# A change to a kernel

A Trainium2 kernel in raw Bass. Each change is traced through the code before it is run; then its result is given, and at the end why.

## The inputs

From the reference program:

~~~python
kernel_name = 'mk_prb_d1_jaxref_r8_2837e1'
~~~

The reference program's inputs, by name, type and shape:

~~~text
L0_attn_hidden_states: float32 [8, 512, 128]
L0_attn_Wq: float32 [128, 128]
L0_attn_bq: float32 [128]
L0_attn_Wk: float32 [128, 128]
L0_attn_bk: float32 [128]
L0_attn_Wv: float32 [128, 128]
L0_attn_bv: float32 [128]
L0_attn_Wo: float32 [128, 128]
L0_attn_bo: float32 [128]
L0_attn_Wpk: float32 [128, 128]
L0_attn_bpk: float32 [128]
L0_attn_Wpq: float32 [128, 128]
L0_attn_bpq: float32 [128]
L0_attn_rel_emb: float32 [64, 128]
L0_attn_ln_g: float32 [128]
L0_attn_ln_b: float32 [128]
L0_ffn_router_w: float32 [8, 128]
L0_ffn_w1_w: float32 [8, 512, 128]
L0_ffn_w1_b: float32 [8, 512]
L0_ffn_w2_w: float32 [8, 128, 512]
L0_ffn_w2_b: float32 [8, 128]
L0_ffn_wg_w: float32 [8, 512, 128]
L0_ffn_wg_b: float32 [8, 512]
~~~

## The kernel

This version passes the check below. Parts that the changes do not touch are left out, as marked.

~~~python
from contextlib import ExitStack
import numpy as np
import concourse.bass as bass
from concourse import mybir
F32 = mybir.dt.float32
BF16 = mybir.dt.bfloat16
F32R = mybir.dt.float32r
ALU = mybir.AluOpType
ACT = mybir.ActivationFunctionType
AX = mybir.AxisListType.X
P = 128
B, S, H = 8, 512, 128
NH, HD = 16, 8
NT = S // P
SPAN = 32
NPOS = 2 * SPAN
E, F = 8, 512
NF = F // P
WCOLS = 3 * E * F
EPS = 1e-5
SCALE = 1.0 / float(np.sqrt(np.float32(HD * 3)))
SEQ_A = (0, 0, 1, 1, 0, 2)
SEQ_B = (0, 1, 0, 1, 2, 0)
KR = len(SEQ_A) * HD
REC_ROWS = KR + 3
REC_Q, REC_K63, REC_K0, REC_K = 0, 1, 2, 3
BLK = 64
BAND_HI = 57
BAND_LO = 64
NB = BAND_HI + BAND_LO + 1
TAIL = 2 * BLK - 1 - BAND_LO
WROW = NB + TAIL
PITCH = 264
WIN = 3 * BLK
QOFF = BAND_LO - BAND_HI
KSTART = QOFF + TAIL
BW = S + 2 * BLK
GH = 4
NG = B * NH // GH
LAG = 3
# ... lines 41 to 48 left out
def constants():
    rows = bucket_rows()
    at = lambda delta: rows[delta + S - 1]
    assert all(at(d) == NPOS - 1 for d in range(BAND_HI + 1, S)) and all(at(-d) == 0 for d in range(BAND_LO, S))
    pick_k = np.zeros((NPOS, NB + 2), np.float32)
    pick_q = np.zeros((NPOS, NB + 2), np.float32)
    for t in range(NB):
        pick_k[at(BAND_HI - t), t] += 1
        pick_q[at(t - BAND_LO), t] += 1
    pick_k[NPOS - 1, :NB] -= 1
    pick_q[NPOS - 1, :NB] -= 1
# ... lines 60 to 63 left out
    before = np.broadcast_to(np.tril(np.ones((E, E), np.float32), -1).reshape(1, E * E), (P, E * E))
    return {"ident": np.eye(P, dtype=np.float32), "pick_k": pick_k, "pick_q": pick_q,
            "headmask": headmask, "before": np.ascontiguousarray(before)}
def chain(eng, sem, base, total):
    count = [0]
    def step(ins, wait=True):
        count[0] += 1
        assert count[0] <= total
        ins.then_inc(sem, 1)
        if wait:
            eng.wait_ge(sem, base + count[0])
    return step
def wait_apart(eng, passed, *waits):
    for sem, value in waits:
        eng.wait_ge(sem, value)
    eng.sem_inc(passed, 1)
def build(nc, a):
    with ExitStack() as top:
        dram = lambda name, shape, dt=F32: nc.dram_tensor(name, shape, dt, kind="Internal").ap()
# ... lines 83 to 92 left out
        sb_top = lambda name, shape, dt=F32: top.enter_context(nc.sbuf_tensor(name, shape, dt))
        ident = sb_top("ident_sb", [P, P])
        with ExitStack() as upto_experts:
            weights = upto_experts.enter_context(nc.sbuf_tensor("weights", [P, 2, WCOLS], F32R))
            setup_and_project(nc, a, scratch, ident, weights)
            experts(nc, a, scratch, weights)
        attention(nc, scratch, ident)
        output(nc, a, scratch, ident)
def setup_and_project(nc, a, scratch, ident, weights):
    rec, tab = scratch["rec"], scratch["tab"]
    with ExitStack() as ctx:
        sb = lambda name, shape, dt=F32: ctx.enter_context(nc.sbuf_tensor("a_" + name, shape, dt))
        psb = lambda name: ctx.enter_context(nc.psum_tensor("a_ps_" + name, [P, S], F32))
        sem = lambda name: ctx.enter_context(nc.semaphore("a_" + name))
# ... lines 107 to 111 left out
        before = sb("before", [P, E * E])
# ... lines 113 to 133 left out
        X = sb("X", [P, 4, S])
        XR = sb("XR", [P, 4, S])
        XP = [sb(f"XP{i}", [P, 3, 4, S], BF16) for i in range(2)]
        far = sb("far", [2 * NH, S])
        farr = sb("farr", [2 * NH, S])
        farp = [sb(f"farp{i}", [2 * NH, 3, S], BF16) for i in range(2)]
# ... lines 140 to 162 left out
        sch, passed = sem("sch"), sem("passed")
        loads = [(ident[:, :], a["ident"]), (router[:, :], a["router_t"]), (before[:, :], a["before"]),
                 (headmask[:, :], a["headmask"]), (rel[:, :], a["rel_emb"])]
        loads += [(w[n][:, :], a[n]) for n in names]
# ... lines 167 to 169 left out
        NLOAD = 16 * len(loads)
        n_init = 2 * GH + 2
        n_tab = 2 * 6
        STORES = 12 + 2 + 1 + 1
        def sequences(eng, body):
            for side in range(2):
                body(side, side, True, False)
            with eng.Fori(1, B // 2 - 1) as u:
                for side in range(2):
                    body(u * 2 + side, side, False, False)
            for side in range(2):
                body(B - 2 + side, side, False, True)
        def so_far(b, side, each):
            return (b - side) * (each // 2) + each
        def free(eng, b, side, first):
            if not first:
                eng.wait_ge(stored[side], so_far(b, side, 16 * STORES) - 16 * STORES)
        block = ctx.enter_context(nc.Block())
        @block.sync
        def _(sp):
            for dst, src in loads:
                sp.dma_start(dst, src).then_inc(loaded, 16)
            for side in range(2):
                sp.dma_start(x[side][:, :, :], a["x"][side].rearrange("(t p) c -> p t c", p=P)).then_inc(xloaded[side], 16)
            sp.wait_ge(ones_ready, 2)
            for slot in range(GH):
                for term in range(2):
                    dst = scratch["skew"][slot, term].rearrange("(t p c) -> p t c", t=NT, p=P)
                    sp.dma_start(dst, zeros[:, :].rearrange("p (t c) -> p t c", t=NT)).then_inc(inited, 16)
            for o in (REC_Q, REC_K):
                sp.dma_start(rec[:, KR:REC_ROWS, o * S:(o + 1) * S],
                             ones[:, :].rearrange("p (r s) -> p r s", r=3)).then_inc(inited, 16)
            sp.wait_ge(tables, 5)
            for g in range(6):
                for o, seq in ((0, SEQ_B), (1, SEQ_A)):
                    sp.dma_start(tab.rearrange("h (g d) c -> g h d c", d=HD)[g, :, :, o * NB:(o + 1) * NB],
                                 tabp[:, seq[g], o, :]).then_inc(inited, 16)
            def load(b, side):
                sp.dma_start(x[side][:, :, :], a["x"][bass.ds(b, 1)].rearrange("o (t p) c -> p (o t) c", p=P)
                             ).then_inc(xloaded[side], 16)
            def store(b, side, first, last):
                rec_b = rec[bass.ds(b * NH, NH)]
                done = stored[side]
                XP_, farp_ = XP[side], farp[side]
                wait_apart(sp, passed, (xnt_ready, b + 1))
                if not last:
                    load(b + 2, side)
                sp.dma_start(scratch["xnt"][bass.ds(b, 1)].rearrange("o p s -> (o p) s"), xnt[side][:, :]).then_inc(xstored[side], 16)
                wait_apart(sp, passed, (val_ready, b + 1))
                sp.dma_start(scratch["val"][bass.ds(b, 1)].rearrange("o p c -> (o p) c"),
                             val[side][:, :, :, :].rearrange("p h t d -> p (h t d)")).then_inc(done, 16)
                wait_apart(sp, passed, (gts_ready, b + 1))
                sp.dma_start(scratch["gate"][:, bass.ds(b * S, S)].rearrange("e (t k) -> t e k", t=NT),
                             gts[side][:, :]).then_inc(done, 16)
                wait_apart(sp, passed, (flow, b + 1))
                for f in range(2):
                    sp.dma_start(rec_b[:, KR:KR + 3, (1 + f) * S:(2 + f) * S],
                                 farp_[f * NH:(f + 1) * NH, :, :]).then_inc(done, 16)
                wait_apart(sp, passed, (low, b + 1))
                for g in range(6):
                    rows = slice(g * HD, (g + 1) * HD)
                    sp.dma_start(rec_b[:, rows, 0:S], XP_[:, SEQ_A[g], 0, :]).then_inc(done, 16)
                    sp.dma_start(rec_b[:, rows, S:4 * S],
                                 XP_[:, SEQ_B[g], 1:4, :].rearrange("p o s -> p (o s)")).then_inc(done, 16)
            sequences(sp, store)
            for side in range(2):
                sp.wait_ge(stored[side], B // 2 * 16 * STORES)
                sp.wait_ge(xstored[side], B // 2 * 16)
            sp.wait_ge(inited, 16 * (n_init + n_tab))
        @block.gpsimd
        def _(pool):
            nc.gpsimd.memset(ones[:, :], 1.0).then_inc(ones_ready, 1)
            nc.gpsimd.memset(zeros[:, :], 0.0).then_inc(ones_ready, 1)
            nc.gpsimd.memset(expo[:, :], -0.5).then_inc(ones_ready, 1)
            pool.wait_ge(ones_ready, 3)
            pool.wait_ge(srstd_in, 1)
            nc.gpsimd.tensor_tensor(r0[0:NPOS, 0:1], vv[0:NPOS, 0:1], expo[0:NPOS, 0:1], ALU.pow).then_inc(srstd_out, 1)
            def load_weights(n):
                pool.dma_start(raw[n % 2][:, :], a["weights"][:, n * (WCOLS // B):(n + 1) * (WCOLS // B)]).then_inc(raw_in[n % 2], 16)
            load_weights(0)
            load_weights(1)
            for b in range(B):
                pool.wait_ge(rstd_in, b + 1)
                nc.gpsimd.tensor_tensor(r0[:, :], vv[:, :], expo[:, :], ALU.pow).then_inc(rstd_out, 1)
                piece = slice(b * (WCOLS // B), (b + 1) * (WCOLS // B))
                pool.wait_ge(raw_in[b % 2], 16 * (b // 2 + 1))
                nc.gpsimd.tensor_copy(weights[:, 0, piece], raw[b % 2][:, :]).then_inc(w_high, 1)
                pool.wait_ge(w_high, b + 1)
                nc.gpsimd.tensor_tensor(weights[:, 1, piece], raw[b % 2][:, :], weights[:, 0, piece], ALU.subtract).then_inc(w_low, 1)
                pool.wait_ge(w_low, b + 1)
                if b + 2 < B:
                    load_weights(b + 2)
        @block.tensor
        def _(pe):
            pe.wait_ge(loaded, NLOAD)
            pe.wait_ge(re_ready, 1)
            nc.tensor.transpose(ps_x[:, 0:NPOS], re[:, :], ident[0:NPOS, 0:NPOS]).then_inc(ret_ps, 1)
            pe.wait_ge(ret_ready, 1)
            nc.tensor.matmul(ps_q[0:NPOS, 0:H], ret[:, :], w["Wpk"][:, :], start=True, stop=True)
            nc.tensor.matmul(ps_k[0:NPOS, 0:H], ret[:, :], w["Wpq"][:, :], start=True, stop=True).then_inc(pos_ps, 1)
            pe.wait_ge(pos_ready, 1)
            nc.tensor.matmul(ps_v[:, 0:NB + 2], pos[:, 0, :], pick["pick_k"][:, :], start=True, stop=True)
            nc.tensor.matmul(ps_l[:, 0:NB + 2], pos[:, 1, :], pick["pick_q"][:, :], start=True, stop=True).then_inc(tab_ps, 1)
            pe.wait_ge(tables, 5)
            def flip(b):
                pe.wait_ge(xn_ready, b + 1)
                for t in range(NT):
                    ins = nc.tensor.transpose(ps_x[:, t * P:(t + 1) * P], xn[:, t, :], ident[:, :])
                ins.then_inc(xnt_ps, 1)
            def project(b, side, first, last):
                pe.wait_ge(xnt_ready, b + 1)
                for t in range(NT):
                    tok = xnt[side][:, t * P:(t + 1) * P]
                    nc.tensor.matmul(ps_l[:, t * E:(t + 1) * E], tok, router[:, :], start=True, stop=True)
                    ins = nc.tensor.matmul(ps_v[:, t * H:(t + 1) * H], tok, w["Wv"][:, :], start=True, stop=True)
                ins.then_inc(vl_ps, 1)
                if not (isinstance(b, int) and b == 0):
                    pe.wait_ge(X_ready, b)
                nc.tensor.matmul(ps_k[:, :], w["Wk"][:, :], xnt[side][:, :], start=True, stop=True)
                nc.tensor.matmul(ps_q[:, :], w["Wq"][:, :], xnt[side][:, :], start=True, stop=True).then_inc(qk_ps, 1)
                pe.wait_ge(k_ready, b + 1)
                nc.tensor.matmul(ps_w[0:2 * NH, :], wfar[:, :, :].rearrange("p f h -> p (f h)"), X[:, REC_K, :],
                                 start=True, stop=True).then_inc(far_ps, 1)
                if not (last and side == 1):
                    flip(b + 1)
                pe.wait_ge(gt_ready, b + 1)
                nc.tensor.transpose(ps_g[0:NT * E, 0:P], gt[:, :, :].rearrange("p t e -> p (t e)"),
                                    ident[:, :]).then_inc(gt_ps, 1)
            flip(0)
            sequences(pe, project)
        @block.scalar
        def _(act):
            act.wait_ge(ret_ps, 1)
            nc.scalar.activation(ret[:, :], ps_x[:, 0:NPOS], ACT.Copy).then_inc(ret_ready, 1)
            act.wait_ge(tables, 5)
            def take_transposed(b, side):
                act.wait_ge(xnt_ps, b + 1)
                nc.scalar.activation(xnt[side][:, :], ps_x[:, :], ACT.Copy).then_inc(xnt_ready, 1)
            def split(b, side, first, last):
                free(act, b, side, first)
                act.wait_ge(lg_ready, b + 1)
                nc.scalar.activation(ex[:, :, :], lg[:, :, :], ACT.Exp).then_inc(ex_ready, 1)
                act.wait_ge(qk_ps, b + 1)
                nc.scalar.activation(X[:, REC_K, :], ps_k[:, :], ACT.Identity, bias=col["bk"][:, :]).then_inc(k_ready, 1)
                nc.scalar.activation(X[:, REC_Q, :], ps_q[:, :], ACT.Identity, bias=col["bq"][:, :])
                nc.scalar.activation(X[:, REC_K63, :], ps_k[:, :], ACT.Identity, bias=bk63[:, :])
                nc.scalar.activation(X[:, REC_K0, :], ps_k[:, :], ACT.Identity, bias=bk0[:, :]).then_inc(X_ready, 1)
                act.wait_ge(X_ready, b + 1)
                nc.scalar.activation(XP[side][:, 0], X[:, :, :], ACT.Copy).then_inc(high, 1)
                act.wait_ge(far_ps, b + 1)
                nc.scalar.activation(far[:, :], ps_w[0:2 * NH, :], ACT.Copy).then_inc(far_out, 1)
                act.wait_ge(far_out, b + 1)
                nc.scalar.activation(farp[side][:, 0, :], far[:, :], ACT.Copy).then_inc(fhigh, 1)
                if not (last and side == 1):
                    if not (isinstance(b, int) and b == 0):
                        act.wait_ge(xstored[1 - side], so_far(b + 1, 1 - side, 16) - 16)
                    take_transposed(b + 1, 1 - side)
                act.wait_ge(rest, b + 1)
                nc.scalar.activation(XP[side][:, 1], XR[:, :, :], ACT.Copy).then_inc(middle, 1)
                act.wait_ge(frest, b + 1)
                nc.scalar.activation(farp[side][:, 1, :], farr[:, :], ACT.Copy).then_inc(fmiddle, 1)
                act.wait_ge(gt_ps, b + 1)
                nc.scalar.activation(gts[side][:, :], ps_g[0:NT * E, 0:P], ACT.Copy).then_inc(gts_ready, 1)
            take_transposed(0, 0)
            sequences(act, split)
        @block.vector
        def _(dve):
            def rstd(step, rows, cols, sent, returned, back):
                v, y, t1, t2, out = (m[0:rows, 0:cols] for m in (vv, r0, r1, r2, rs))
                dve.wait_ge(returned, back)
                step(nc.vector.tensor_tensor(t1, y, y, ALU.mult))
                step(nc.vector.tensor_tensor(t2, t1, v, ALU.mult))
                step(nc.vector.tensor_scalar(t1, t2, -0.5, 1.5, ALU.mult, ALU.add))
                step(nc.vector.tensor_tensor(out, t1, y, ALU.mult))
# ... lines 344 to 369 left out
            L_LN, L_GATES = 2 * NT + 4, 8
            def normalise(b, side):
# ... lines 372 to 374 left out
                for t in range(NT):
                    step(nc.vector.bn_stats(st[:, t, :], x_[:, t, :]), wait=False)
                wait_apart(dve, passed, (lch, b * L_LN + NT))
                for t in range(NT):
# ... lines 379 to 381 left out
                for t in range(NT):
                    ins = nc.vector.tensor_scalar(xn[:, t, :], x_[:, t, :], mv[:, t, 0:1], rs[:, t:t + 1],
                                                  ALU.subtract, ALU.mult)
                ins.then_inc(xn_ready, 1)
            def gates_and_split(b, side, first, last):
                step = chain(dve, dch, b * L_GATES, L_GATES)
# ... lines 388 to 414 left out
                dve.wait_ge(fhigh, b + 1)
                nc.vector.tensor_tensor(farr[:, :], far[:, :], farp[side][:, 0, :], ALU.subtract).then_inc(frest, 1)
                dve.wait_ge(middle, b + 1)
                nc.vector.tensor_tensor(XP[side][:, 2], XR[:, :, :], XP[side][:, 1], ALU.subtract).then_inc(low, 1)
# ... lines 419 to 422 left out
def experts(nc, a, scratch, weights):
    with ExitStack() as ctx:
        sb = lambda name, shape, dt=F32: ctx.enter_context(nc.sbuf_tensor("m_" + name, shape, dt))
        psb = lambda name: ctx.enter_context(nc.psum_tensor("m_ps_" + name, [P, S], F32))
        sem = lambda name: ctx.enter_context(nc.semaphore("m_" + name))
        DEEP = 3
# ... lines 429 to 452 left out
        PASSES = ((0, 0), (0, 1), (1, 0))
        block = ctx.enter_context(nc.Block())
        K = E * NF
        KK, EE = 2 * K, 2 * E
        SPLIT_AT = (8, K + 8)
        def where(k):
            return k // K, k // NF % E, k % NF
        def after(u, k, by):
            return (u, k + by) if k + by < KK else (u + 1, k + by - KK)
        def turns(eng, body):
            with eng.Fori(0, B // 2 - 1) as u:
                body(u, False)
            body(B // 2 - 1, True)
        def reused(eng, sem, value):
            if not isinstance(value, int) or value > 0:
                eng.wait_ge(sem, value)
        @block.sync
        def _(sp):
            def load(b, side, between=()):
                sp.dma_start(xnt[side][:, :], scratch["xnt"][bass.ds(b, 1)].rearrange("o p s -> (o p) s")).then_inc(x_in[side], 16)
                for dst, src in between:
                    sp.dma_start(dst, src).then_inc(loaded, 16)
                sp.dma_start(gate[side][:, :, :], scratch["gate"][:, bass.ds(b * S, S)].unsqueeze(0).to_broadcast([P, E, S])
                             ).then_inc(gate_in[side], 16)
            def store(b, side):
                wait_apart(sp, passed, (summed, (b + 1) * E))
                sp.dma_start(scratch["yt"][bass.ds(b, 1)].rearrange("o p s -> (o p) s"), acc[side][:, :]).then_inc(ys[side], 16)
            load(0, 0, loads)
            load(1, 1)
            with sp.Fori(0, B // 2 - 1) as u:
                for side in range(2):
                    store(u * 2 + side, side)
                    load(u * 2 + side + 2, side)
            for side in range(2):
                store(B - 2 + side, side)
                sp.wait_ge(ys[side], 16 * (B // 2))
        @block.tensor
        def _(pe):
            def product(out, left, right, first=True, last=True):
                for n, (p, q) in enumerate(PASSES):
                    ins = nc.tensor.matmul(out, left[p], right[q], start=first and n == 0, stop=last and n == len(PASSES) - 1)
                return ins
            def up(u, k):
                side, e, f = where(k)
                at = slice(e * F + f * P, e * F + (f + 1) * P)
                x = [xp[side][:, p, :] for p in range(2)]
                if k % K == 0:
                    pe.wait_ge(x_low, u * 2 + side + 1)
                reused(pe, ge_ready, u * KK + k - 1)
                product(ps_g[k % 2][:, :], [wg[:, p, at] for p in range(2)], x).then_inc(g_ready, 1)
                reused(pe, h_ready, u * KK + k - 1)
                product(ps_u[k % 2][:, :], [w1[:, p, at] for p in range(2)], x).then_inc(u_ready, 1)
            def down(u, k):
                side, e, f = where(k)
                at = slice((e * NF + f) * H, (e * NF + f + 1) * H)
                if f == 0 and k >= 2 * NF:
                    pe.wait_ge(part_ready, u * EE + k // NF - 1)
                pe.wait_ge(h_low, u * KK + k + 1)
                product(ps_y[e % 2][:, :], [w2[:, p, at] for p in range(2)], [hp[:, k % (DEEP + 1), p, :] for p in range(2)],
                        f == 0, f == NF - 1).then_inc(h_used, 1)
            for k in range(DEEP):
                up(0, k)
            def body(u, last):
                for k in range(KK):
                    down(u, k)
                    if not last or k + DEEP < KK:
                        up(*after(u, k, DEEP))
            turns(pe, body)
        @block.scalar
        def _(act):
            act.wait_ge(loaded, 16 * len(loads))
            def split(u, side):
                act.wait_ge(x_in[side], (u + 1) * 16)
                nc.scalar.activation(xp[side][:, 0, :], xnt[side][:, :], ACT.Copy).then_inc(x_high, 1)
            def high(u, k):
                act.wait_ge(h_ready, u * KK + k + 1)
                if k > DEEP:
                    act.wait_ge(h_used, u * KK + k - DEEP)
                nc.scalar.activation(hp[:, k % (DEEP + 1), 0, :], h[:, k % 2, :], ACT.Copy).then_inc(h_high, 1)
            def gelu(u, k):
                side, e, f = where(k)
                act.wait_ge(g_ready, u * KK + k + 1)
                if k != 1:
                    reused(act, h_ready, u * KK + k - 1)
                nc.scalar.activation(ge[:, k % 2, :], ps_g[k % 2][:, :], ACT.Gelu, bias=bg[:, e, f:f + 1]).then_inc(ge_ready, 1)
            split(0, 0)
            gelu(0, 0)
            def body(u, last):
                for k in range(KK):
                    if k == SPLIT_AT[0]:
                        split(u, 1)
                    if k == SPLIT_AT[1] and not last:
                        split(u + 1, 0)
                    high(u, k)
                    if not last or k + 1 < KK:
                        gelu(*after(u, k, 1))
                if not last:
                    act.wait_ge(h_used, (u + 1) * KK - DEEP)
            turns(act, body)
        @block.vector
        def _(dve):
            dve.wait_ge(loaded, 16 * len(loads))
            def split(u, side):
                dve.wait_ge(x_high, u * 2 + side + 1)
                nc.vector.tensor_tensor(xp[side][:, 1, :], xnt[side][:, :], xp[side][:, 0, :], ALU.subtract).then_inc(x_low, 1)
            def low(u, k):
                dve.wait_ge(h_high, u * KK + k + 1)
                nc.vector.tensor_tensor(hp[:, k % (DEEP + 1), 1, :], h[:, k % 2, :], hp[:, k % (DEEP + 1), 0, :],
                                        ALU.subtract).then_inc(h_low, 1)
            def hidden(u, k):
                side, e, f = where(k)
                dve.wait_ge(ge_ready, u * KK + k + 1)
                dve.wait_ge(u_ready, u * KK + k + 1)
                if k != 1:
                    reused(dve, h_low, u * KK + k - 1)
                nc.vector.scalar_tensor_tensor(out=h[:, k % 2, :], in0=ps_u[k % 2][:, :], scalar=b1[:, e, f:f + 1],
                                               in1=ge[:, k % 2, :], op0=ALU.add, op1=ALU.mult).then_inc(h_ready, 1)
            def gated(u, n):
                side, d = divmod(n, E)
                dve.wait_ge(h_used, u * KK + (n + 1) * NF)
                if d == 0:
                    dve.wait_ge(gate_in[side], (u + 1) * 16)
                    dve.wait_ge(acc_set, u * 2 + side + 1)
                if d >= 2:
                    dve.wait_ge(summed, u * EE + n - 1)
                nc.vector.scalar_tensor_tensor(out=part[:, d % 2, :], in0=ps_y[d % 2][:, :], scalar=b2[:, d:d + 1],
                                               in1=gate[side][:, d, :], op0=ALU.add, op1=ALU.mult).then_inc(part_ready, 1)
            split(0, 0)
            hidden(0, 0)
            def body(u, last):
                for k in range(KK):
                    if k == SPLIT_AT[0]:
                        split(u, 1)
                    if k == SPLIT_AT[1] and not last:
                        split(u + 1, 0)
                    low(u, k)
                    if not last or k + 1 < KK:
                        hidden(*after(u, k, 1))
                    if (k + 1) % NF == NF - 1 and k + 1 >= NF:
                        gated(u, (k + 1) // NF - 1)
                gated(u, EE - 1)
            turns(dve, body)
        @block.gpsimd
        def _(pool):
            nc.gpsimd.memset(zero[:, :], 0.0).then_inc(zeroed, 1)
            pool.wait_ge(zeroed, 1)
            pool.wait_ge(loaded, 16 * len(loads))
            def add_up(b, side):
                nc.gpsimd.tensor_scalar(acc[side][:, :], zero[:, :], bo[:, :], None, ALU.add).then_inc(acc_set, 1)
                pool.wait_ge(acc_set, b + 1)
                for e in range(E):
                    pool.wait_ge(part_ready, b * E + e + 1)
                    nc.gpsimd.tensor_tensor(acc[side][:, :], acc[side][:, :], part[:, e % 2, :], ALU.add).then_inc(summed, 1)
                    pool.wait_ge(summed, b * E + e + 1)
            for side in range(2):
                add_up(side, side)
            with pool.Fori(1, B // 2) as u:
                for side in range(2):
                    wait_apart(pool, passed, (ys[side], u * 16))
                    add_up(u * 2 + side, side)
def attention(nc, scratch, ident):
    rec, tab, skew = scratch["rec"], scratch["tab"], scratch["skew"]
    with ExitStack() as ctx:
        sb = lambda name, shape, dt=F32: ctx.enter_context(nc.sbuf_tensor("c_" + name, shape, dt))
        psb = lambda name: ctx.enter_context(nc.psum_tensor("c_ps_" + name, [P, S], F32))
        sem = lambda name: ctx.enter_context(nc.semaphore("c_" + name))
        recs = [sb(f"rec{i}", [REC_ROWS, GH, 4 * S], BF16) for i in range(2)]
        tabs = [sb(f"tab{i}", [KR, GH, 2 * NB], BF16) for i in range(2)]
        terms = [sb(f"terms{i}", [P, 2, NT, WROW]) for i in range(2)]
        wide = [sb(f"wide{j}", [P, 2, NT, BW]) for j in range(GH)]
        prob = sb("prob", [P, 4, S])
        probt = [sb(f"probt{i}", [P, GH, NT, S]) for i in range(2)]
        low = sb("low", [P, 16])
        rsum = sb("rsum", [P, GH, NT])
        rinv = [sb(f"rinv{i}", [P, GH, NT]) for i in range(2)]
        vin = sb("vin", [P, GH * NT, HD])
        vz = sb("vz", [P, GH * NT, 32])
        osb = sb("osb", [P, S])
        cout = sb("cout", [P, NT, GH * HD])
        ps_c, ps_o = psb("c"), psb("o")
        ps_s = [psb(f"s{i}") for i in range(4)]
        ps_t = [psb(f"t{i}") for i in range(2)]
        rec_in = [sem(f"rec_in{i}") for i in range(2)]
        rk_in = [sem(f"rk_in{i}") for i in range(2)]
        skew_out = [sem(f"skew_out{j}") for j in range(GH)]
        skew_in = [sem(f"skew_in{j}") for j in range(GH)]
        cleared, corners, v_in, v_ready, ctx_out = (sem(n) for n in ("cleared", "corners", "v_in", "v_ready", "ctx_out"))
        cq_ps, ck_ps, cq_sb, ck_sb, tails = sem("cq_ps"), sem("ck_ps"), sem("cq_sb"), sem("ck_sb"), sem("tails")
        s_ready, m_ready, p_ready, t_ready = sem("s_ready"), sem("m_ready"), sem("p_ready"), sem("t_ready")
        evac = {"dve": sem("evac_dve"), "act": sem("evac_act")}
        pv_done, o_sb, o_t, c_ready = sem("pv_done"), sem("o_sb"), sem("o_t"), sem("c_ready")
        r_ready, passed = sem("r_ready"), sem("passed")
        TILES = GH * NT
        on_dve = [t for t in range(TILES) if t % NT == 1]
        on_act = [t for t in range(TILES) if t not in on_dve]
        terms_at = lambda j: 2 if j == 0 else 1
        PV_AT = (3, 5, 7, 9)
        OUT_AT, FLIP_AT, NORM_AT = 11, 13, 14
        def evacuated(eng, g, t):
            who, mine = ("dve", on_dve) if t in on_dve else ("act", on_act)
            eng.wait_ge(evac[who], g * len(mine) + mine.index(t) + 1)
        def after(G):
            return G[0] + 1, 1 - G[1]
        def before(G):
            return G[0] - 1, 1 - G[1]
        def back(G, t, by):
            return (G, t - by) if t >= by else (before(G), t - by + TILES)
        def ahead(G, j, by):
            return (G, j + by) if j + by < GH else (after(G), j + by - GH)
        def groups(eng, run):
            run((0, 0), True, False)
            run((1, 1), False, False)
            with eng.Fori(1, NG // 2 - 1) as u:
                run((u * 2, 0), False, False)
                run((u * 2 + 1, 1), False, False)
            run((NG - 2, 0), False, False)
            run((NG - 1, 1), False, True)
        def reused(eng, sem, value):
            if not isinstance(value, int) or value > 0:
                eng.wait_ge(sem, value)
        block = ctx.enter_context(nc.Block())
        @block.sync
        def _(sp):
            def load_rec(G):
                g, side = G
                mine = rec[bass.ds(g * GH, GH)].rearrange("h r c -> r h c")
                into = recs[side]
                hg = g % (NH // GH)
                sp.dma_start(tabs[side][:, :, :], tab[bass.ds(hg * GH, GH)].rearrange("h r c -> r h c")).then_inc(rec_in[side], 16)
                sp.dma_start(into[:, :, 0:S], mine[:, :, 0:S]).then_inc(rec_in[side], 16)
                sp.dma_start(into[0:KR, :, 3 * S:4 * S], mine[0:KR, :, 3 * S:4 * S]).then_inc(rec_in[side], 16)
                sp.dma_start(into[:, :, S:3 * S], mine[:, :, S:3 * S]).then_inc(rk_in[side], 16)
            def read_skew(G, j, fresh=False):
                g = G[0]
                if not fresh:
                    wait_apart(sp, passed, (s_ready, (g - 1) * TILES + (j + 1) * NT))
                    wait_apart(sp, passed, (m_ready, (g - 1) * TILES + (j + 1) * NT))
                wait_apart(sp, passed, (skew_out[j], (g + 1) * 32))
                for half in range(2):
                    for term in range(2):
                        flat = skew[j, term]
                        src = bass.AP(flat.tensor, flat.offset + half * BLK * PITCH + term * KSTART,
                                      [[PITCH, BLK], [P * PITCH, NT], [1, WIN]])
                        whole = wide[j][half * BLK:(half + 1) * BLK, term, :, :]
                        dst = bass.AP(whole.tensor, whole.offset + half * BLK,
                                      [list(whole.ap[0]), [BW + P, NT], [1, WIN]])
                        sp.dma_start(dst, src).then_inc(skew_in[j], 16)
            def load_v(G):
                g = G[0]
                b, hg = g // (NH // GH), g % (NH // GH)
                sp.dma_start(vin[:, :, :], scratch["val"][bass.ds(b, 1), :, bass.ds(hg * (GH * NT * HD), GH * NT * HD)]
                             .rearrange("o p (c d) -> (o p) c d", d=HD)).then_inc(v_in, 16)
            def store_ctx(g):
                b, hg = g // (NH // GH), g % (NH // GH)
                dst = scratch["ctx"][bass.ds(b, 1), :, bass.ds(hg * (GH * HD), GH * HD)]
                sp.wait_ge(c_ready, g + 1)
                sp.dma_start(dst.rearrange("o (t p) c -> p (o t) c", p=P), cout[:, :, :]).then_inc(ctx_out, 16)
            load_rec((0, 0))
            load_rec((1, 1))
            sp.wait_ge(corners, GH)
            for j in range(3):
                sp.wait_ge(cleared, j + 1)
                read_skew((0, 0), j, True)
            def run(G, first, last):
                g = G[0]
                for j in range(GH):
                    if j == GH - 1 and not (isinstance(g, int) and g >= NG - 2):
                        wait_apart(sp, passed, (s_ready, (g + 1) * TILES))
                        load_rec(after(after(G)))
                    if not last or j + 3 < GH:
                        if first and j == 0:
                            sp.wait_ge(cleared, GH)
                        read_skew(*ahead(G, j, 3), fresh=first and j == 0)
                    if j == 1:
                        if not first:
                            wait_apart(sp, passed, (v_ready, g + 1))
                        load_v(G)
                    if j == 3 and not first:
                        store_ctx(g - 1)
            groups(sp, run)
            store_ctx(NG - 1)
            sp.wait_ge(ctx_out, 16 * NG)
        @block.gpsimd
        def _(pool):
            for m in wide:
                for i in range(NT):
                    nc.gpsimd.memset(m[:, 1, i, i * P:i * P + BLK], 0.0)
                    ins = nc.gpsimd.memset(m[:, 1, i, i * P + WIN:i * P + WIN + BLK], 0.0)
                ins.then_inc(corners, 1)
            nc.gpsimd.memset(vz[:, :, :], 0.0).then_inc(v_ready, 1)
            pool.wait_ge(v_ready, 1)
            def tail(G, j):
                n = G[0] * GH + j
                m = terms[j % 2]
                wait_apart(pool, passed, (cq_sb, n + 1))
                nc.gpsimd.tensor_copy(m[:, 0, :, NB:WROW], m[:, 0, :, NB - 1:NB].to_broadcast([P, NT, TAIL])).then_inc(tails, 1)
                wait_apart(pool, passed, (ck_sb, n + 1))
                nc.gpsimd.tensor_copy(m[:, 1, :, 0:TAIL], m[:, 1, :, TAIL:TAIL + 1].to_broadcast([P, NT, TAIL])).then_inc(tails, 1)
            def write_skew(G, j, fresh=False):
                g = G[0]
                wait_apart(pool, passed, (tails, (g * GH + j + 1) * 2))
                if not fresh:
                    wait_apart(pool, passed, (skew_in[j], g * 64))
                for half in range(2):
                    flat = skew[j, 0]
                    dst = bass.AP(flat.tensor, flat.offset + half * BLK * PITCH + QOFF,
                                  [[PITCH + 1, BLK], [P * PITCH, 2 * NT], [1, WROW]])
                    rows = slice(half * BLK, (half + 1) * BLK)
                    pool.dma_start(dst, terms[j % 2][rows, :, :, :].rearrange("p a t c -> p (a t) c")).then_inc(skew_out[j], 16)
            for j in range(GH):
                tail((0, 0), j)
                write_skew((0, 0), j, True)
            def run(G, first, last):
                g = G[0]
                for j in range(GH):
                    if j == 3:
                        wait_apart(pool, passed, (v_in, (g + 1) * 16), *([] if first else [(pv_done, g)]))
                        nc.gpsimd.tensor_copy(vz[:, :, 0:HD], vin[:, :, :]).then_inc(v_ready, 1)
                    if not last:
                        tail(after(G), j)
                        write_skew(after(G), j)
            groups(pool, run)
        @block.tensor
        def _(pe):
            def content_terms(G, j, first_ever=False):
                g, side = G
                if not first_ever:
                    pe.wait_ge(ck_sb, g * GH + j)
                if j == 0:
                    pe.wait_ge(rec_in[side], (g - side) * 24 + 48)
                for i in range(NT):
                    last = nc.tensor.matmul(ps_c[:, i * NB:(i + 1) * NB], recs[side][0:KR, j, i * P:(i + 1) * P],
                                            tabs[side][:, j, 0:NB], start=True, stop=True)
                last.then_inc(cq_ps, 1)
            def key_terms(G, j):
                g, side = G
                pe.wait_ge(cq_sb, g * GH + j + 1)
                for i in range(NT):
                    last = nc.tensor.matmul(ps_c[:, i * NB:(i + 1) * NB], recs[side][0:KR, j, 3 * S + i * P:3 * S + (i + 1) * P],
                                            tabs[side][:, j, NB:2 * NB], start=True, stop=True)
                last.then_inc(ck_ps, 1)
            def scores(G, t, reuse):
                j, i = divmod(t, NT)
                g, side = G
                r, k = recs[side][:, j, :], wide[j]
                if reuse:
                    (gp, _), tp = back(G, t, 4)
                    pe.wait_ge(p_ready, gp * TILES + tp + 1)
                if i == 0:
                    if j == 0:
                        pe.wait_ge(rk_in[side], (g - side) * 8 + 16)
                    pe.wait_ge(skew_in[j], (g + 1) * 64)
                out = ps_s[t % 4]
                q = r[:, i * P:(i + 1) * P]
                edge = (i + 1) * P
                far = edge + BLK
                at = BLK + i * P
                nc.tensor.matmul(out[:, 0:edge], q, r[:, S:S + edge], start=True, stop=False, skip_group_check=True)
                if i < NT - 1:
                    nc.tensor.matmul(out[0:BLK, edge:far], q[:, 0:BLK], r[:, 2 * S + edge:2 * S + far],
                                     start=False, stop=False, skip_group_check=True)
                    nc.tensor.matmul(out[BLK:P, edge:far], q[:, BLK:P], r[:, S + edge:S + far],
                                     start=False, stop=False, skip_group_check=True)
                    nc.tensor.matmul(out[:, far:S], q, r[:, 2 * S + far:3 * S], start=False, stop=False, skip_group_check=True)
                    nc.tensor.matmul(out[BLK:P, edge:far], k[:, 1, i + 1, at + BLK:at + P], ident[:, 0:BLK],
                                     start=False, stop=False, skip_group_check=True)
                if i > 0:
                    nc.tensor.matmul(out[0:BLK, i * P - BLK:i * P], k[:, 1, i - 1, at:at + BLK],
                                     ident[:, BLK:P], start=False, stop=False, skip_group_check=True)
                nc.tensor.matmul(out[:, i * P:edge], k[:, 1, i, at:at + P], ident[:, :], is_transpose=True,
                                 start=False, stop=True, skip_group_check=True).then_inc(s_ready, 1)
            def transposes(G, t, reuse):
                if reuse:
                    (gp, _), tp = back(G, t, 2)
                    evacuated(pe, gp, tp)
                pe.wait_ge(p_ready, G[0] * TILES + t + 1)
                for kt in range(NT):
                    last = nc.tensor.transpose(ps_t[t % 2][:, kt * P:(kt + 1) * P], prob[:, t % 4, kt * P:(kt + 1) * P], ident[:, :])
                last.then_inc(t_ready, 1)
            def weigh_values(G, kt):
                g, side = G
                if kt == 0:
                    pe.wait_ge(v_ready, g + 2)
                    reused(pe, c_ready, g)
                    evacuated(pe, g, on_dve[-1])
                    evacuated(pe, g, on_act[-1])
                for j in range(GH):
                    out = nc.tensor.matmul(ps_o[32 * j:32 * j + 32, :], vz[:, j * NT + kt, :], probt[side][:, j, kt, :],
                                           start=kt == 0, stop=kt == NT - 1, tile_position=(0, 32 * j))
                if kt == NT - 1:
                    out.then_inc(pv_done, 1)
            def flip_sums(g):
                pe.wait_ge(o_sb, g + 1)
                for i in range(NT):
                    ins = nc.tensor.transpose(ps_o[:, i * P:(i + 1) * P], osb[:, i * P:(i + 1) * P], ident[:, :])
                ins.then_inc(o_t, 1)
            for j in range(GH):
                content_terms((0, 0), j, j == 0)
                key_terms((0, 0), j)
            for t in range(LAG):
                scores((0, 0), t, False)
            def run(G, first, last):
                for t in range(TILES):
                    j, i = divmod(t, NT)
                    if i == terms_at(j) and not last:
                        content_terms(after(G), j)
                    if i == terms_at(j) + 1 and not last:
                        key_terms(after(G), j)
                    if t + LAG < TILES:
                        scores(G, t + LAG, not (first and t + LAG < 4))
                    elif not last:
                        scores(after(G), t + LAG - TILES, True)
                    transposes(G, t, not (first and t < 2))
                    if not first:
                        if t in PV_AT:
                            weigh_values(before(G), PV_AT.index(t))
                        if t == FLIP_AT:
                            flip_sums(G[0] - 1)
            groups(pe, run)
            for kt in range(NT):
                weigh_values((NG - 1, 1), kt)
            flip_sums(NG - 1)
        @block.vector
        def _(dve):
            def written_out(G, j):
                (g, _), jp = (G, j - 2) if j >= 2 else (before(G), j + 2)
                dve.wait_ge(skew_out[jp], (g + 1) * 32)
            def take_content(G, j, fresh=False):
                dve.wait_ge(cq_ps, G[0] * GH + j + 1)
                if not fresh:
                    written_out(G, j)
                nc.vector.tensor_copy(terms[j % 2][:, 0, :, 0:NB], ps_c[:, 0:NT * NB].rearrange("p (t c) -> p t c", c=NB)).then_inc(cq_sb, 1)
            def take_key(G, j, fresh=False):
                dve.wait_ge(ck_ps, G[0] * GH + j + 1)
                if not fresh:
                    written_out(G, j)
                nc.vector.tensor_copy(terms[j % 2][:, 1, :, TAIL:WROW], ps_c[:, 0:NT * NB].rearrange("p (t c) -> p t c", c=NB)).then_inc(ck_sb, 1)
            def lowest(G, t):
                j, i = divmod(t, NT)
                g = G[0]
                waits = [(s_ready, g * TILES + t + 1)]
                if i == 0:
                    waits.append((skew_in[j], (g + 1) * 64))
                wait_apart(dve, passed, *waits)
                s = ps_s[t % 4][:, :]
                nc.vector.tensor_tensor_reduce(out=s, in0=s, in1=wide[j][:, 0, i, BLK:BLK + S], scale=-SCALE, scalar=3.0e38,
                                               op0=ALU.add, op1=ALU.min, accum_out=low[:, t:t + 1]).then_inc(m_ready, 1)
            def take_transposes(G, t):
                g, side = G
                dve.wait_ge(t_ready, g * TILES + t + 1)
                j, i = divmod(t, NT)
                nc.vector.tensor_copy(probt[side][:, j, :, i * P:(i + 1) * P], ps_t[t % 2][:, :].rearrange("p (k q) -> p k q", k=NT)
                                      ).then_inc(evac["dve"], 1)
            def invert(G, j):
                g, side = G
                dve.wait_ge(p_ready, g * TILES + (j + 1) * NT)
                nc.vector.reciprocal(rinv[side][:, j, :], rsum[:, j, :]).then_inc(r_ready, 1)
            def normalise(G):
                g, side = G
                dve.wait_ge(o_t, g + 1)
                dve.wait_ge(r_ready, (g + 1) * GH)
                reused(dve, ctx_out, g * 16)
                nc.vector.tensor_tensor(cout[:, :, :].rearrange("p t (j d) -> p t j d", j=GH),
                                        ps_o[:, :].rearrange("p (t j d) -> p t j d", t=NT, j=GH)[:, :, :, 0:HD],
                                        rinv[side][:, :, :].rearrange("p j t -> p t j").unsqueeze(3).to_broadcast([P, NT, GH, HD]),
                                        ALU.mult).then_inc(c_ready, 1)
            def clear(j):
                nc.vector.memset(wide[j][:, 0, :, :], 0.0).then_inc(cleared, 1)
            for j in range(GH):
                take_content((0, 0), j, j < 2)
                take_key((0, 0), j, j < 2)
                if j < 2:
                    clear(j)
            for t in range(LAG):
                lowest((0, 0), t)
            clear(2)
            clear(3)
            def run(G, first, last):
                g = G[0]
                for t in range(TILES):
                    j, i = divmod(t, NT)
                    if i == terms_at(j) and not last:
                        take_content(after(G), j)
                    if i == terms_at(j) + 1 and not last:
                        take_key(after(G), j)
                    if t + LAG < TILES:
                        lowest(G, t + LAG)
                    elif not last:
                        lowest(after(G), t + LAG - TILES)
                    if t in on_dve:
                        if not first and t == on_dve[0]:
                            reused(dve, pv_done, g - 1)
                        take_transposes(G, t)
                    if i == 0:
                        if j == 1 and not first:
                            reused(dve, c_ready, g - 1)
                        if j > 0:
                            invert(G, j - 1)
                        elif not first:
                            invert(before(G), GH - 1)
                    if t == NORM_AT and not first:
                        normalise(before(G))
            groups(dve, run)
            invert((NG - 1, 1), GH - 1)
            normalise((NG - 1, 1))
        @block.scalar
        def _(act):
            def exponentiate(G, t, reuse):
                j, i = divmod(t, NT)
                act.wait_ge(m_ready, G[0] * TILES + t + 1)
                if reuse:
                    (gp, _), tp = back(G, t, 4)
                    act.wait_ge(t_ready, gp * TILES + tp + 1)
                nc.scalar.activation(prob[:, t % 4, :], ps_s[t % 4][:, :], ACT.Exp, bias=low[:, t:t + 1], scale=-1.0,
                                     accum_out=rsum[:, j, i:i + 1]).then_inc(p_ready, 1)
            for t in range(LAG):
                exponentiate((0, 0), t, False)
            def take_sums(g):
                act.wait_ge(pv_done, g + 1)
                reused(act, o_t, g)
                nc.scalar.activation(osb[:, :], ps_o[:, :], ACT.Copy).then_inc(o_sb, 1)
            def run(G, first, last):
                g, side = G
                for t in range(TILES):
                    j, i = divmod(t, NT)
                    if t + LAG < TILES:
                        exponentiate(G, t + LAG, not (first and t + LAG < 4))
                    elif not last:
                        exponentiate(after(G), t + LAG - TILES, True)
                    if t in on_act:
                        act.wait_ge(t_ready, g * TILES + t + 1)
                        if not first and t == on_act[0]:
                            reused(act, pv_done, g - 1)
                        nc.scalar.activation(probt[side][:, j, :, i * P:(i + 1) * P],
                                             ps_t[t % 2][:, :].rearrange("p (k q) -> p k q", k=NT), ACT.Copy).then_inc(evac["act"], 1)
                    if t == OUT_AT and not first:
                        take_sums(g - 1)
            groups(act, run)
            take_sums(NG - 1)
def output(nc, a, scratch, ident):
    with ExitStack() as ctx:
        sb = lambda name, shape, dt=F32: ctx.enter_context(nc.sbuf_tensor("d_" + name, shape, dt))
        psb = lambda name: ctx.enter_context(nc.psum_tensor("d_ps_" + name, [P, S], F32))
        sem = lambda name: ctx.enter_context(nc.semaphore("d_" + name))
        wo = sb("wo", [P, H])
        TURN = 4
        cin = [sb(f"cin{i}", [P, NT, H]) for i in range(TURN)]
        yt = [sb(f"yt{i}", [P, S]) for i in range(TURN)]
        x = [sb(f"x{i}", [P, NT, H]) for i in range(TURN)]
        ct = [sb(f"ct{i}", [P, S]) for i in range(2)]
        res = [sb(f"res{i}", [P, NT, H]) for i in range(TURN)]
        ps_c = [psb(f"c{i}") for i in range(2)]
        ps_r = [psb(f"r{i}") for i in range(2)]
        w_in, c_t, ct_ready, r_ready, res_ready = (sem(n) for n in ("w_in", "c_t", "ct_ready", "r_ready", "res_ready"))
        c_in = [sem(f"c_in{i}") for i in range(TURN)]
        xy_in = [sem(f"xy_in{i}") for i in range(TURN)]
        outs = [sem(f"out{i}") for i in range(TURN)]
        block = ctx.enter_context(nc.Block())
        @block.sync
        def _(sp):
            def load(b, i):
                one = bass.ds(b, 1)
                sp.dma_start(cin[i][:, :, :], scratch["ctx"][one].rearrange("o (t p) c -> p (o t) c", p=P)).then_inc(c_in[i], 16)
                sp.dma_start(yt[i][:, :], scratch["yt"][one].rearrange("o p s -> (o p) s")).then_inc(xy_in[i], 16)
                sp.dma_start(x[i][:, :, :], a["x"][one].rearrange("o (t p) c -> p (o t) c", p=P)).then_inc(xy_in[i], 16)
            def store(b, i):
                sp.wait_ge(res_ready, b + 1)
                sp.dma_start(a["out"][bass.ds(b, 1)].rearrange("o (t p) c -> p (o t) c", p=P), res[i][:, :, :]).then_inc(outs[i], 16)
            load(0, 0)
            sp.dma_start(wo[:, :], a["Wo"]).then_inc(w_in, 16)
            for i in range(1, TURN):
                load(i, i)
            with sp.Fori(0, B // TURN - 1) as u:
                for i in range(TURN):
                    store(u * TURN + i, i)
                    load(u * TURN + i + TURN, i)
            for i in range(TURN):
                store(B - TURN + i, i)
            for i in range(TURN):
                sp.wait_ge(outs[i], 16 * (B // TURN))
        @block.tensor
        def _(pe):
            pe.wait_ge(w_in, 16)
            with pe.Fori(0, B // TURN) as u:
                def flip(i):
                    pe.wait_ge(c_in[i], (u + 1) * 16)
                    if i >= 2:
                        pe.wait_ge(ct_ready, u * TURN + i - 1)
                    for t in range(NT):
                        ins = nc.tensor.transpose(ps_c[i % 2][:, t * P:(t + 1) * P], cin[i][:, t, :], ident[:, :])
                    ins.then_inc(c_t, 1)
                def add_up(i):
                    pe.wait_ge(ct_ready, u * TURN + i + 1)
                    pe.wait_ge(xy_in[i], (u + 1) * 32)
                    if i >= 2:
                        pe.wait_ge(res_ready, u * TURN + i - 1)
                    for t in range(NT):
                        at = slice(t * P, (t + 1) * P)
                        nc.tensor.matmul(ps_r[i % 2][:, at], ct[i % 2][:, at], wo[:, :], start=True, stop=False, skip_group_check=True)
                        ins = nc.tensor.matmul(ps_r[i % 2][:, at], yt[i][:, at], ident[:, :], start=False, stop=True,
                                               is_transpose=True, skip_group_check=True)
                    ins.then_inc(r_ready, 1)
                flip(0)
                for i in range(1, TURN):
                    flip(i)
                    add_up(i - 1)
                add_up(TURN - 1)
                pe.wait_ge(res_ready, u * TURN + TURN)
        @block.scalar
        def _(act):
            with act.Fori(0, B // TURN) as u:
                for i in range(TURN):
                    act.wait_ge(c_t, u * TURN + i + 1)
                    if i >= 2:
                        act.wait_ge(r_ready, u * TURN + i - 1)
                    nc.scalar.activation(ct[i % 2][:, :], ps_c[i % 2][:, :], ACT.Copy).then_inc(ct_ready, 1)
        @block.vector
        def _(dve):
            def add(b, i):
                dve.wait_ge(r_ready, b + 1)
                nc.vector.tensor_tensor(res[i][:, :, :], ps_r[i % 2][:, :].rearrange("p (t c) -> p t c", t=NT), x[i][:, :, :],
                                        ALU.add).then_inc(res_ready, 1)
            for i in range(TURN):
                add(i, i)
            with dve.Fori(1, B // TURN) as u:
                for i in range(TURN):
                    dve.wait_ge(outs[i], u * 16)
                    add(u * TURN + i, i)
def kernel(**inputs):
# ... lines 1082 to 1098 left out
    }
    nc = _bacc.Bacc("TRN2", target_bir_lowering=False, num_devices=1)
    feed, a = {}, {}
    for name, v in arrays.items():
        feed[f"in_{name}"] = np.ascontiguousarray(v)
        a[name] = nc.dram_tensor(f"in_{name}", v.shape, mybir.dt.from_np(v.dtype), kind="ExternalInput").ap()
    a["out"] = nc.dram_tensor("out_0", (B, S, H), F32, kind="ExternalOutput").ap()
# ... lines 1106 to 1108 left out
~~~

## The check

Each version is built for the chip and then run in the instruction-level simulator with its race detector on. The run must end, and the outputs must be finite and agree with the reference within bounds. A version can fail by a data race, a semaphore race, a deadlock, NaN or inf, wrong values, a read of memory that it has not written, or a refusal by the build. The simulator fills memory that was never written with NaN and refuses most reads of bytes that still belong to an earlier tile. The race detector takes semaphore waits and drains, with what follows from them, as order. Queue order serves between TensorE's matmuls and transposes, except in the row-tile case below; on another engine it does not order a compute instruction's write after an earlier compute instruction's read, whatever the distance. It also counts as data races, when nothing orders them, two engines on one PSUM bank and 32-partition quadrant, reads included; two matmuls from different row tiles of one tiling mode into one bank and quadrant; and two Pool instructions in which different Q7 cores both read or both write the same 16 partitions, the cores being counted from each operand's start partition. A wait on an engine's compute instruction covers its earlier compute instructions. Most reads of SBUF or PSUM bytes last written under another tensor's name are refused, padding included.

## Change 1, to the kernel above

~~~diff
--- before.py
+++ after.py
@@ -736,8 +736,8 @@
         def _(pool):
             for m in wide:
                 for i in range(NT):
-                    nc.gpsimd.memset(m[:, 1, i, i * P:i * P + BLK], 0.0)
-                    ins = nc.gpsimd.memset(m[:, 1, i, i * P + WIN:i * P + WIN + BLK], 0.0)
+                    nc.gpsimd.memset(m[:, 1, i, max(i * P - BLK, 0):i * P + BLK], 0.0)
+                    ins = nc.gpsimd.memset(m[:, 1, i, i * P + WIN:min(i * P + WIN + P, BW)], 0.0)
                 ins.then_inc(corners, 1)
             nc.gpsimd.memset(vz[:, :, :], 0.0).then_inc(v_ready, 1)
             pool.wait_ge(v_ready, 1)
@@ -814,11 +814,11 @@
                     nc.tensor.matmul(out[BLK:P, edge:far], q[:, BLK:P], r[:, S + edge:S + far],
                                      start=False, stop=False, skip_group_check=True)
                     nc.tensor.matmul(out[:, far:S], q, r[:, 2 * S + far:3 * S], start=False, stop=False, skip_group_check=True)
-                    nc.tensor.matmul(out[BLK:P, edge:far], k[:, 1, i + 1, at + BLK:at + P], ident[:, 0:BLK],
+                    nc.tensor.matmul(out[:, edge:far], k[0:BLK, 1, i + 1, at:at + P], ident[0:BLK, 0:BLK], is_transpose=True,
                                      start=False, stop=False, skip_group_check=True)
                 if i > 0:
-                    nc.tensor.matmul(out[0:BLK, i * P - BLK:i * P], k[:, 1, i - 1, at:at + BLK],
-                                     ident[:, BLK:P], start=False, stop=False, skip_group_check=True)
+                    nc.tensor.matmul(out[:, i * P - BLK:i * P], k[BLK:P, 1, i - 1, at:at + P], ident[BLK:P, BLK:P], is_transpose=True,
+                                     start=False, stop=False, skip_group_check=True)
                 nc.tensor.matmul(out[:, i * P:edge], k[:, 1, i, at:at + P], ident[:, :], is_transpose=True,
                                  start=False, stop=True, skip_group_check=True).then_inc(s_ready, 1)
             def transposes(G, t, reuse):
~~~

### Trace

1. The diff, in order.
   - Hunk 1, line a (Pool): the left memset of `wide[j]` term 1, block i, becomes columns `max(i*P - BLK, 0)` to `i*P + BLK`.
   - Hunk 1, line b: the right memset becomes `i*P + WIN` to `min(i*P + WIN + P, BW)`. `corners` is unchanged.
   - Hunk 2, line a (PE, i < 3): the matmul now writes `out[:, edge:far]` from `k[0:BLK, 1, i + 1, at:at + P]` and `ident[0:BLK, 0:BLK]`, with `is_transpose`.
   - Hunk 2, line b (PE, i > 0): it writes `out[:, i*P - BLK:i*P]` from `k[BLK:P, 1, i - 1, at:at + P]` and `ident[BLK:P, BLK:P]`. The bank is `ps_s[t % 4]`; semaphores are untouched.

2. Memset bounds. WIN = 192 and BW = 640.
   - i=0: 0–64 and 192–320.
   - i=1: 64–192 and 320–448.
   - i=2: 192–320 and 448–576.
   - i=3: 320–448 and 576–640 (704 is cut by `min`).
   - All lie in the row and none overlap within a block. Every start partition is 0, so each Q7 core keeps its own 16 partitions.

3. Could the skew DMAs overwrite the new zeros or race with them? With base = 128·i, `dst` fills base..base+192 for rows 0–63 and base+64..base+256 for rows 64–127. The sync queue waits `corners` >= GH before any `read_skew`, and all memsets precede that count. The zeros base-64..base (rows 0–63) and base+256..base+320 (rows 64–127) are never touched by a DMA. `clear` writes only term 0.

4. Are all bytes of the new reads written? For i=0 the upper read is block 1, rows 0–63, columns 64–192: 64–128 are zero, 128–192 come from the DMA. For i=2 it is block 3, columns 320–448, with zeros to 384 and DMA data after. The lower read at i=1 is block 0, rows 64–127, columns 192–320: DMA to 256, zeros after. At i=3 it is block 2 (base 256), columns 448–576: DMA to 512, zeros to 576. Reads at i=0 of block 1 need `skew_in[j]`, which reaches `(g + 1) * 64` only after all four DMAs of that j, so that side is ordered.

5. Do the values agree? Upper, new: out[p, c] = k[c, base-64+p]. For p >= 64 this is k[c, base+p-64], the old value; for p < 64 it adds zero. Lower, new: out[p, c] = k[64+c, base+192+p], the old value for p < 64 and zero above. Shapes are [64,128] transposed against a [64,64] identity, giving [128,64]. Both operands start on the same partition, 0 or 64, and fp32 goes to fp32 PSUM. The passing diagonal line already accumulates an `is_transpose` result onto fp32 PSUM. Arithmetic holds.

6. Which part of the PE array does each product use? The old correction matmuls had K = 128 (`k[:, ...]`), one full-height tile. The new ones have K = 64. The Trainium skill's TensorE page says the row tile comes from where `lhsT`/`rhs` start in SBUF. The upper product sits at rows 0–63 and the lower at rows 64–127, both with M = 128 output columns: two row tiles of one 64-row mode.

7. Do these two meet in one bank with no order? Take t=1 (j=0, i=1): edge=256, far=320, at=192, `out = ps_s[1]`. The upper product writes columns 256–320 from rows 0–63. The very next PE instruction, the lower product, writes columns 64–128 from rows 64–127. Both write all four quadrants of the same 2 KiB bank. No wait or semaphore stands between them. Disjoint columns do not help: the Trainium skill's PSUM page states that different row tiles may not access one bank at the same time and that software must synchronise them, and that such writes raise the collision. Queue order is excluded across row tiles.

8. Do other places show it? At t=3 (i=3) there is no upper product; the lower one at rows 64–127 follows the `q` product with K = REC_ROWS = 51 from partition 0, again one bank. If 51 rows are carried by a 64-row tile, that is a second instance. At i=0 only the upper product is issued, and its half starts at row 0 as the `q` products do. i=2 repeats step 7.

9. No added wait changes any semaphore count, so deadlock has no source here. Legality, coverage and values all hold in steps 2 to 5. The finding is step 7, certain at the second score tile on every schedule. Forecast: the race detector should report two matmuls from different row tiles writing one PSUM bank and quadrant.

Verdict before the run: it fails with a data race (chance of passing: 6 in 100).

### Result

The version failed with a data race.

~~~text
PsumBankConflict: PSUM bank conflict (core 0): PE WRITE(c_ps_s1) and the earlier PE WRITE(c_ps_s1) both use PSUM bank 3, partitions 0-31, and nothing orders them: the earlier instruction is PE instruction #2480 and engine PE is only synchronized with PE instructions through #2465. PSUM collision: two Tensor Engine matmuls from different row tiles (stationary operands at SBUF partitions 0 and 64, tiling mode 64x128) write the same PSUM bank quadrant (partitions 0-127 and 0-127) without ordering. The PE array runs different row tiles of one tiling mode concurrently; on trn2 this is NRT error 1004 (PSUM_COLLISION) at 4 or more fp32 columns per matmul and silently wrong sums at 1-2 columns.
Prior Instruction I-6145 :  PE Matmult out=[dt.float32@c_ps_s1_set+256:[[512, 128], [1, 64]]] in=[dt.float32@ident_sb_set:[[128, 64], [1, 64]], dt.float32@c_wide0_set+4032:[[5120, 64], [1, 128]]] start_tensor_calc=False stop_tensor_calc=False is_transpose=True tile_size=(64, 128) tile_position=(0, 0) 
Current Instruction I-6146 :  PE Matmult out=[dt.float32@c_ps_s1_set+64:[[512, 128], [1, 64]]] in=[dt.float32@ident_sb_set+8256:[[128, 64], [1, 64]], dt.float32@c_wide0_set+330432:[[5120, 64], [1, 128]]] start_tensor_calc=False stop_tensor_calc=False is_transpose=True tile_size=(64, 128) tile_position=(64, 0) 
~~~

## Trying a fix

Step 7 found it: #2480 (I-6145) is the upper product, `c_wide0` partition 0 into `c_ps_s1+256`; I-6146 is the lower, partition 64, into `c_ps_s1+64`. Step 8's `q` products also sit at row 0, so the lower product is the one to leave row tile 64; the new zeros permit full height.

~~~diff
--- before.py
+++ after.py
@@ -818,5 +818,5 @@
                                      start=False, stop=False, skip_group_check=True)
                 if i > 0:
-                    nc.tensor.matmul(out[:, i * P - BLK:i * P], k[BLK:P, 1, i - 1, at:at + P], ident[BLK:P, BLK:P], is_transpose=True,
+                    nc.tensor.matmul(out[:, (i - 1) * P:i * P], k[:, 1, i - 1, at:at + P], ident[:, :], is_transpose=True,
                                      start=False, stop=False, skip_group_check=True)
                 nc.tensor.matmul(out[:, i * P:edge], k[:, 1, i, at:at + P], ident[:, :], is_transpose=True,
~~~

The lower product becomes a 128-row transpose of the diagonal's form, so no score product starts at partition 64. Its extra 64 output columns add rows 0–63 of block i-1, columns base+192 to base+320, which the widened memset zeroed and no DMA touches. Those outputs were already written by the `start=True` product. The upper one shares row tile 0 with `q`. The remaining risk is an untested upper transpose of 64 rows; counts and space stay unchanged. Chance of passing: 88 in 100.

The patched version passed the check.

The run confirms that the order fault is gone and that the 64-row upper transpose passes beside the 128-row lower one; the patched version was not run on a chip. The patch cures the fault without added order. It gives up the lower product's half height.

## Why change 1 failed

The deciding rule is in the Trainium skill's PSUM page and the check: different row tiles of one tiling mode may not write one bank and quadrant unordered, and queue order does not serve between them. Before the change, both corrections took all 128 partitions of `k`, and the `q` products started at partition 0, so no two row tiles of one mode met in a score bank.

The fault is one that a chip would meet: the PSUM page measured error 1004 at 4 or more columns, and these products write 64 (not run on a chip).

The trace in hindsight. Step 7 decided it, and step 6 supplied the two row tiles. The recounts hold: memset ranges in step 2, reads in step 4 (448–576 at i=3) and transposed indices in step 5.

Step 8's second instance, at t=3 after the K = 51 `q` product, was conditional on a 64-row tile for 51 rows. No run shows it, since the failing run stopped at t=1. The patched version lacks it, because its `i > 0` product is full height.

The patched version keeps the widened memsets and the upper transposed product, so the doubts of steps 2 to 5 about those two are settled for the check. Its lower transpose also reads rows 0–63 of block i-1 from base+192 to base+320. Step 2's right memset covers those columns, and step 3's DMA range for those rows ends at base+192, so they stay zero.

To carry over. When a full-height matmul into a shared PSUM bank is cut to a smaller row tile, check its row tile against the other matmuls of the same tiling mode that write the same bank and quadrant. Different row tiles of one tiling mode, such as half-height ones that start at 0 and 64, need synchronization between them when they write one bank and quadrant; neither queue order nor disjoint columns keeps them apart there.
